# A change to a kernel

A Trainium2 kernel in Tile for eight cores. Each change is traced through the code before it is run; then its result is given, and at the end why.

## The reference

~~~python
import numpy as np
import jax
import jax.numpy as jnp
def _softmax(x, axis=-1):
    return jax.nn.softmax(x, axis=axis)
def _gelu(x):
    return jax.nn.gelu(x, approximate=True)
def _silu(x):
    return jax.nn.silu(x)
def _sigmoid(x):
    return jax.nn.sigmoid(x)
def _layernorm(x, axis=-1, eps=1e-05):
    m = jnp.mean(x, axis=axis, keepdims=True)
    v = jnp.var(x, axis=axis, keepdims=True)
    return (x - m) / jnp.sqrt(v + eps)
def _scatter_add(tgt, idx, src, axis=0):
    return tgt.at[idx].add(src)
def _segment_sum(src, seg, n):
    return jax.ops.segment_sum(src, seg, n)
kernel_name = 'mk_adaln_ffn_d1_seqx_r2_7ba202'
def setup_float32(seed: int=0):
    np.random.seed(seed)
    _w = jnp.asarray
    def _rec_inputs():
        import jax
        import jax.numpy as jnp
        _rk = jax.random.key(0)
        x = -0.0002071 + 1 * jax.random.normal(jax.random.fold_in(_rk, 1), (8, 512, 512), jnp.float32)
        _lenS = 512 - jax.random.randint(jax.random.fold_in(_rk, 7), (8,), 0, max(1, 512 // 4) + 1, jnp.int32)
        _lenS2 = 512 - jax.random.randint(jax.random.fold_in(_rk, 8), (8,), 0, max(1, 512 // 4) + 1, jnp.int32)
        cond_8 = jax.random.uniform(jax.random.fold_in(_rk, 11), (8, 8), jnp.float32, 0.0, 0.983423)
        return (x, cond_8)
    x, cond_8 = _rec_inputs()
    def _L0_cond_setup():
        import jax, jax.numpy as jnp
        import numpy as np
        R = 16
        ALPHA = 32.0
        SCALING = ALPHA / R
        key = jax.random.key(0)
        ks = jax.random.split(key, 6)
        B, T, C, O, E = (16, 750, 512, 512, 8)
        x = jax.random.normal(ks[0], (B, T, C), dtype=jnp.float32)
        w = jax.random.uniform(ks[1], (B, E), dtype=jnp.float32)
        W_base = jax.random.normal(ks[2], (O, C), dtype=jnp.float32) * 0.02
        b_base = jax.random.normal(ks[3], (O,), dtype=jnp.float32) * 0.02
        As = jax.random.normal(ks[4], (E, R, C), dtype=jnp.float32) * 0.02
        Bs = jax.random.normal(ks[5], (E, O, R), dtype=jnp.float32) * 0.02
        return {'x': x, 'w': w, 'W_base': W_base, 'b_base': b_base, 'As': As, 'Bs': Bs}
    _L0_cond_all = _L0_cond_setup()
    _L0_cond_in = {k: v for k, v in _L0_cond_all.items() if k in ('W_base', 'b_base', 'As', 'Bs')}
    del _L0_cond_all
    def _L0_ffn_setup():
        import jax, jax.numpy as jnp
        import numpy as np
        D_MODEL = 512
        D_FF = 2048
        N_EXPERTS = 8
        D_EXPERT = D_FF // N_EXPERTS
        TOP_K = 2
        LB_WEIGHT = 0.01
        B, S = (4, 1024)
        def _top_k_softmax(logits, k):
            vals, _ = jax.lax.top_k(logits, k)
            thresh = vals[..., -1:]
            masked = jnp.where(logits >= thresh, logits, -jnp.inf)
            return jax.nn.softmax(masked, axis=-1)
        key = jax.random.key(0)
        ks = jax.random.split(key, 8)
        x = jax.random.normal(ks[0], (B, S, D_MODEL), dtype=jnp.float32)
        w1 = jax.random.normal(ks[1], (N_EXPERTS, D_MODEL, D_EXPERT), dtype=jnp.float32) * (1.0 / np.sqrt(D_MODEL))
        b1 = jnp.zeros((N_EXPERTS, D_EXPERT), dtype=jnp.float32)
        w2 = jax.random.normal(ks[2], (N_EXPERTS, D_EXPERT, D_MODEL), dtype=jnp.float32) * (1.0 / np.sqrt(D_EXPERT))
        b2 = jnp.zeros((N_EXPERTS, D_MODEL), dtype=jnp.float32)
        centroids = jax.random.normal(ks[3], (N_EXPERTS, D_MODEL), dtype=jnp.float32) * 0.02
        w_route = jax.random.normal(ks[4], (N_EXPERTS, D_MODEL), dtype=jnp.float32) * (1.0 / np.sqrt(D_MODEL))
        return {'x': x, 'w1': w1, 'b1': b1, 'w2': w2, 'b2': b2, 'centroids': centroids, 'w_route': w_route}
    _L0_ffn_all = _L0_ffn_setup()
    _L0_ffn_in = {k: v for k, v in _L0_ffn_all.items() if k in ('w1', 'b1', 'w2', 'b2', 'centroids', 'w_route')}
    del _L0_ffn_all
    return {'x': x, 'cond_8': cond_8, 'L0_cond_W_base': _L0_cond_in['W_base'], 'L0_cond_b_base': _L0_cond_in['b_base'], 'L0_cond_As': _L0_cond_in['As'], 'L0_cond_Bs': _L0_cond_in['Bs'], 'L0_ffn_w1': _L0_ffn_in['w1'], 'L0_ffn_b1': _L0_ffn_in['b1'], 'L0_ffn_w2': _L0_ffn_in['w2'], 'L0_ffn_b2': _L0_ffn_in['b2'], 'L0_ffn_centroids': _L0_ffn_in['centroids'], 'L0_ffn_w_route': _L0_ffn_in['w_route']}
def reference_float32(x, cond_8, L0_cond_W_base, L0_cond_b_base, L0_cond_As, L0_cond_Bs, L0_ffn_w1, L0_ffn_b1, L0_ffn_w2, L0_ffn_b2, L0_ffn_centroids, L0_ffn_w_route):
    import jax
    import jax.numpy as jnp
    def _L0_cond_ref(x, w, W_base, b_base, As, Bs):
        import jax, jax.numpy as jnp
        import numpy as np
        R = 16
        ALPHA = 32.0
        SCALING = ALPHA / R
        out = jnp.einsum('btc,oc->bto', x, W_base) + b_base
        h = jnp.einsum('btc,erc->bter', x, As)
        lora = jnp.einsum('bter,eor,be->bto', h, Bs, w)
        return out + lora * SCALING
    def _L0_ffn_ref(x, w1, b1, w2, b2, centroids, w_route):
        import jax, jax.numpy as jnp
        import numpy as np
        D_MODEL = 512
        D_FF = 2048
        N_EXPERTS = 8
        D_EXPERT = D_FF // N_EXPERTS
        TOP_K = 2
        LB_WEIGHT = 0.01
        B, S = (4, 1024)
        def _top_k_softmax(logits, k):
            vals, _ = jax.lax.top_k(logits, k)
            thresh = vals[..., -1:]
            masked = jnp.where(logits >= thresh, logits, -jnp.inf)
            return jax.nn.softmax(masked, axis=-1)
        eps = 1e-12
        x_norm = x / jnp.maximum(jnp.linalg.norm(x, axis=-1, keepdims=True), eps)
        c_norm = centroids / jnp.maximum(jnp.linalg.norm(centroids, axis=-1, keepdims=True), eps)
        cos_scores = jnp.einsum('bsd,ed->bse', x_norm, c_norm)
        route_scores = jnp.einsum('bsd,ed->bse', x, w_route)
        logits = cos_scores + route_scores
        gates = _top_k_softmax(logits, TOP_K)
        h = jax.nn.gelu(jnp.einsum('bsd,edh->bseh', x, w1) + b1, approximate=False)
        expert_out = jnp.einsum('bseh,ehd->bsed', h, w2) + b2
        out = jnp.einsum('bse,bsed->bsd', gates, expert_out)
        return out
    x = x + _L0_ffn_ref(_L0_cond_ref(x, cond_8, L0_cond_W_base, L0_cond_b_base, L0_cond_As, L0_cond_Bs), L0_ffn_w1, L0_ffn_b1, L0_ffn_w2, L0_ffn_b2, L0_ffn_centroids, L0_ffn_w_route)
    return x
_drawn_inputs = setup_float32
def setup_float32(seed=0):
    import zlib
    import numpy as np
    out = dict(_drawn_inputs(seed))
    spreads = {'L0_ffn_b1': (0.0, 0.1), 'L0_ffn_b2': (0.0, 0.1)}
    factors = {}
    for name, (base, spread) in spreads.items():
        noise = np.random.default_rng([zlib.crc32(name.encode()), seed]).standard_normal(out[name].shape)
        drawn = base * np.exp(spread * noise) if base else spread * noise
        out[name] = jnp.asarray(drawn.astype(out[name].dtype))
    for name, factor in factors.items():
        out[name] = (out[name] * factor).astype(out[name].dtype)
    return out
def setup_inputs():
    return {k: jnp.asarray(v).astype(jnp.bfloat16) for k, v in setup_float32(0).items()}
def reference(**inputs):
    out = reference_float32(**{k: v.astype(jnp.float32) for k, v in inputs.items()})
    return jax.tree.map(lambda v: v.astype(jnp.bfloat16), out)
~~~

## The kernel

This version passes the check below.

~~~python
import concourse.bass as bass
from concourse import mybir
from concourse.libnrt import (
    PhysicalAddress,
    get_dma_mask_from_physical,
    logical_to_physical_core_id,
)
BF = mybir.dt.bfloat16
F32 = mybir.dt.float32
ALU = mybir.AluOpType
ACT = mybir.ActivationFunctionType
AX = mybir.AxisListType
def input_shard_spec():
    c = ("core_a", "core_b", "hbm")
    return {"x": (c, None, None), "cond_8": (c, None)}
def kernel(tc, ins, outs):
    nc = tc.nc
    out = outs[0]
    x_d = ins["x"]
    cond_d = ins["cond_8"]
    MT = mybir.EngineType
    with (
        tc.sbuf_pool(name="const", bufs=1) as cp,
        tc.tile_pool(name="dram", bufs=1, space=bass.MemoryType.DRAM) as dp,
        tc.psum_pool(name="psa", bufs=5) as psa,
        tc.psum_pool(name="pso", bufs=2) as pso,
        tc.psum_pool(name="pss", bufs=1) as pss,
    ):
        order = tc.manual_schedule(engines={MT.PE, MT.Activation, MT.DVE, MT.Pool, MT.SP})
        order.__enter__()
        x_sb = cp.tile([128, 4, 512], BF, name="x_sb")
        w_sb = cp.tile([128, 4, 512], BF, name="w_sb")
        a_sb = cp.tile([128, 512], BF, name="a_sb")
        b_sb = cp.tile([128, 8, 64], BF, name="b_sb")
        sm_sb = cp.tile([20, 128], BF, name="sm_sb")
        rw_sb = cp.tile([16, 512], BF, name="rw_sb")
        b2_sb = cp.tile([128, 512], BF, name="b2_sb")
        wc_sb = cp.tile([128, 1], BF, name="wc_sb")
        w1_sb = [cp.tile([128, 4, 256], BF, name=f"w1_{e}") for e in range(8)]
        w2_sb = [cp.tile([128, 2, 512], BF, name=f"w2_{e}") for e in range(8)]
        wview = ins["L0_cond_W_base"].rearrange("(k p) c -> p k c", p=128)
        xview = x_d[0].rearrange("(k p) c -> p k c", p=128)
        w1view = ins["L0_ffn_w1"].rearrange("e (k p) h -> e p k h", p=128)
        w2view = ins["L0_ffn_w2"].rearrange("e (k p) d -> e p k d", p=128)
        with nc.allow_non_contiguous_dma(reason="short runs of the low-rank factor"):
            nc.sync.dma_start(
                out=b_sb[:], in_=ins["L0_cond_Bs"].rearrange("e (p j) r -> p e (j r)", j=4)
            )
            nc.sync.dma_start(out=x_sb[:, 0:2], in_=xview[:, 0:2])
            nc.scalar.dma_start(
                out=wc_sb[:], in_=cond_d[0].unsqueeze(1).unsqueeze(2).to_broadcast([8, 16, 1])
            )
        nc.sync.dma_start(out=w_sb[:, 0:2], in_=wview[:, 0:2])
        nc.scalar.dma_start(out=sm_sb[0:4, :], in_=ins["L0_cond_b_base"].rearrange("(k p) -> k p", p=128))
        nc.sync.dma_start(out=a_sb[:], in_=ins["L0_cond_As"].rearrange("e r c -> (e r) c"))
        nc.sync.dma_start(out=w_sb[:, 2:4], in_=wview[:, 2:4])
        nc.sync.dma_start(out=x_sb[:, 2:4], in_=xview[:, 2:4])
        for e in range(8):
            nc.sync.dma_start(out=w1_sb[e][:], in_=w1view[e])
        for e in range(8):
            nc.sync.dma_start(out=w2_sb[e][:], in_=w2view[e])
        zero = cp.tile([128, 512], BF, name="zero")
        nc.vector.memset(zero[:], 0.0)
        warm = cp.tile([128, 1], BF, name="warm")
        nc.scalar.activation(warm[:], zero[:, 0:1], ACT.Gelu)
        ident = cp.tile([128, 128], BF, name="ident")
        nc.vector.memset(ident[:], 1.0)
        nc.gpsimd.affine_select(
            out=ident[:], in_=ident[:], pattern=[[-1, 128]], base=0, channel_multiplier=1,
            compare_op=ALU.is_equal, fill=0.0,
        )
        nc.vector.memset(b2_sb[:], 0.0)
        gT = cp.tile([128, 512], BF, name="gT")
        nc.vector.memset(gT[:], 0.0)
        mh = cp.tile([128, 4], F32, name="mh")
        nc.gpsimd.memset(mh[:], -0.5)
        ones = cp.tile([128, 1], BF, name="ones")
        nc.vector.memset(ones[:], 1.0)
        nc.gpsimd.dma_start(out=sm_sb[4:20, :], in_=ins["L0_ffn_b1"].rearrange("e (k p) -> (e k) p", p=128))
        nc.gpsimd.dma_start(out=rw_sb[0:8, :], in_=ins["L0_ffn_centroids"][:, :])
        nc.gpsimd.dma_start(out=rw_sb[8:16, :], in_=ins["L0_ffn_w_route"][:, :])
        nc.gpsimd.dma_start(out=b2_sb[0:8], in_=ins["L0_ffn_b2"][:, :])
        z_ps = pso.tile([128, 512], F32, name="z_ps", tag="o")
        for _ in range(6):
            nc.tensor.matmul(z_ps[:], lhsT=zero[:, 0:128], rhs=zero[:], start=True, stop=True)
        wc2 = cp.tile([128, 1], F32, name="wc2")
        nc.vector.tensor_scalar(wc2[:], wc_sb[:], 2.0, None, op0=ALU.mult)
        bt = cp.tile([128, 512], BF, name="bt")
        def btrans():
            bt_ps = psa.tile([128, 4, 128], BF, name="bt_ps", tag="a")
            bp = cp.tile([128, 4, 8, 16], BF, name="bp")
            nc.vector.tensor_copy(bp[:], b_sb.rearrange("p e (j r) -> p j e r", j=4))
            for j in range(4):
                nc.tensor.transpose(bt_ps[:, j], bp[:, j].rearrange("p e r -> p (e r)"), ident[:])
            btv = bt.rearrange("q (p j) -> q j p", j=4)
            nc.vector.tensor_scalar(btv[:, :, 0:64], bt_ps[:, :, 0:64], wc2[:], None, op0=ALU.mult)
            nc.scalar.activation(btv[:, :, 64:128], bt_ps[:, :, 64:128], ACT.Copy, scale=wc2[:])
        sm_c = cp.tile([128, 20], F32, name="sm_c")
        def bias_columns():
            sm_ps = pss.tile([128, 20], BF, name="sm_ps", tag="s")
            nc.tensor.transpose(sm_ps[:], sm_sb[:], ident[0:20, 0:20])
            nc.vector.tensor_copy(sm_c[:], sm_ps[:])
        weT = cp.tile([128, 4, 512], BF, name="weT")
        we = {}
        def weff_base(half):
            for c2 in range(2):
                we_ps = psa.tile([128, 2, 256], F32, name="we_ps", tag="a")
                we[half, c2] = we_ps
                for ci in range(2):
                    cs = slice((2 * c2 + ci) * 128, (2 * c2 + ci + 1) * 128)
                    for ki in range(2):
                        nc.tensor.matmul(
                            we_ps[:, ci, ki * 128:(ki + 1) * 128], lhsT=w_sb[:, 2 * half + ki, cs], rhs=ident[:],
                            start=(ci == 0 and ki == 0), stop=False,
                        )
        def weff_lora(half):
            for c2 in range(2):
                we_ps = we[half, c2]
                for ci in range(2):
                    cs = slice((2 * c2 + ci) * 128, (2 * c2 + ci + 1) * 128)
                    nc.tensor.matmul(
                        we_ps[:, ci], lhsT=a_sb[:, cs], rhs=bt[:, half * 256:(half + 1) * 256],
                        start=False, stop=(ci == 1),
                    )
                dst = weT[:, 2 * c2:2 * c2 + 2, half * 256:(half + 1) * 256]
                if c2:
                    nc.scalar.copy(dst, we_ps[:])
                else:
                    nc.vector.tensor_copy(dst, we_ps[:])
        xT = cp.tile([128, 4, 512], BF, name="xT")
        def xpose(q):
            for c2 in range(2):
                xt_ps = psa.tile([128, 2, 256], BF, name="xt_ps", tag="a")
                for ci in range(2):
                    for k in range(2):
                        nc.tensor.transpose(
                            xt_ps[:, ci, k * 128:(k + 1) * 128],
                            x_sb[:, 2 * q + k, (2 * c2 + ci) * 128:(2 * c2 + ci + 1) * 128], ident[:],
                        )
                dst = xT[:, 2 * c2:2 * c2 + 2, q * 256:(q + 1) * 256]
                if c2:
                    nc.scalar.copy(dst, xt_ps[:])
                else:
                    nc.vector.tensor_copy(dst, xt_ps[:])
        yT = cp.tile([128, 4, 512], BF, name="yT")
        sq = cp.tile([128, 4, 512], BF, name="sq")
        s2 = cp.tile([128, 2, 512], BF, name="s2")
        s1 = cp.tile([128, 512], BF, name="s1")
        def ymat(q, ocs):
            qs = slice(q * 256, (q + 1) * 256)
            for oc in ocs:
                y_ps = psa.tile([128, 256], F32, name="y_ps", tag="a")
                for cc in range(4):
                    nc.tensor.matmul(
                        y_ps[:], lhsT=weT[:, cc, oc * 128:(oc + 1) * 128], rhs=xT[:, cc, qs],
                        start=(cc == 0), stop=(cc == 3),
                    )
                if oc % 2:
                    nc.scalar.activation(yT[:, oc, qs], y_ps[:], ACT.Identity, bias=sm_c[:, oc:oc + 1])
                else:
                    nc.vector.tensor_scalar(yT[:, oc, qs], y_ps[:], sm_c[:, oc:oc + 1], None, op0=ALU.add)
        def squares(q):
            qs = slice(q * 256, (q + 1) * 256)
            nc.vector.tensor_tensor(sq[:, :, qs], yT[:, :, qs], yT[:, :, qs], op=ALU.mult)
            nc.vector.tensor_tensor(s2[:, :, qs], sq[:, 0:2, qs], sq[:, 2:4, qs], op=ALU.add)
            nc.vector.tensor_tensor(s1[:, qs], s2[:, 0, qs], s2[:, 1, qs], op=ALU.add)
        h = [cp.tile([128, 2, 512], BF, name=f"h{e}") for e in range(8)]
        def stage1(e, lo, hi):
            for hh in range(2):
                h_ps = psa.tile([128, hi - lo], F32, name="h_ps", tag="a")
                for oc in range(4):
                    nc.tensor.matmul(
                        h_ps[:], lhsT=w1_sb[e][:, oc, hh * 128:(hh + 1) * 128], rhs=yT[:, oc, lo:hi],
                        start=(oc == 0), stop=(oc == 3),
                    )
                nc.scalar.activation(
                    h[e][:, hh, lo:hi], h_ps[:], ACT.Gelu, bias=sm_c[:, 4 + 2 * e + hh:5 + 2 * e + hh]
                )
        btrans()
        xpose(0)
        weff_base(0)
        weff_lora(0)
        bias_columns()
        weff_base(1)
        ymat(0, (0,))
        weff_lora(1)
        ymat(0, (1,))
        xpose(1)
        sq16 = cp.tile([16, 512], F32, name="sq16")
        css = cp.tile([16, 1], F32, name="css")
        nc.scalar.activation(sq16[0:8, :], rw_sb[0:8, :], ACT.Square, accum_out=css[0:8, :])
        nc.gpsimd.tensor_scalar(css[0:8, :], css[0:8, :], 1e-24, None, op0=ALU.max)
        nc.gpsimd.tensor_tensor(css[0:8, :], css[0:8, :], mh[0:8, 0:1], op=ALU.pow)
        ymat(0, (2, 3))
        ymat(1, (0, 1))
        nc.vector.tensor_scalar(rw_sb[0:8, :], rw_sb[0:8, :], css[0:8, :], None, op0=ALU.mult)
        squares(0)
        ymat(1, (2, 3))
        rw_ps = pss.tile([128, 4, 16], BF, name="rw_ps", tag="s")
        for k in range(4):
            nc.tensor.transpose(rw_ps[:, k, :], rw_sb[:, k * 128:(k + 1) * 128], ident[0:16, 0:16])
        rwT = cp.tile([128, 4, 16], BF, name="rwT")
        nc.vector.tensor_copy(rwT[:], rw_ps[:])
        squares(1)
        stage1(0, 0, 256)
        stage1(1, 0, 256)
        lg_ps = pss.tile([128, 4, 17], F32, name="lg_ps", tag="s")
        for t in range(4):
            ts = slice(t * 128, (t + 1) * 128)
            for oc in range(4):
                nc.tensor.matmul(lg_ps[:, t, 0:16], lhsT=yT[:, oc, ts], rhs=rwT[:, oc], start=(oc == 0), stop=(oc == 3))
            nc.tensor.matmul(lg_ps[:, t, 16:17], lhsT=s1[:, ts], rhs=ones[:], start=True, stop=True)
        rn = cp.tile([128, 4, 1], F32, name="rn")
        nc.vector.tensor_scalar(rn[:], lg_ps[:, :, 16:17], 1e-24, None, op0=ALU.max)
        nc.gpsimd.tensor_tensor(rn[:, :, 0], rn[:, :, 0], mh[:], op=ALU.pow)
        lg = cp.tile([128, 4, 8], F32, name="lg")
        nc.vector.tensor_tensor(lg[:], lg_ps[:, :, 0:8], rn[:].to_broadcast([128, 4, 8]), op=ALU.mult)
        nc.vector.tensor_tensor(lg[:], lg[:], lg_ps[:, :, 8:16], op=ALU.add)
        srt = cp.tile([128, 4, 8], F32, name="srt")
        for t in range(4):
            nc.vector.max(srt[:, t, :], lg[:, t, :])
        dl = cp.tile([128, 4, 8], F32, name="dl")
        nc.vector.tensor_tensor(dl[:], lg[:], srt[:, :, 0:1].to_broadcast([128, 4, 8]), op=ALU.subtract)
        mk = cp.tile([128, 4, 8], F32, name="mk")
        nc.vector.tensor_tensor(mk[:], lg[:], srt[:, :, 1:2].to_broadcast([128, 4, 8]), op=ALU.is_ge)
        stage1(2, 0, 256)
        stage1(3, 0, 256)
        th = cp.tile([128, 4, 8], F32, name="th")
        nc.scalar.activation(th[:], dl[:], ACT.Tanh, scale=0.5)
        den = cp.tile([128, 4, 8], F32, name="den")
        nc.vector.tensor_scalar(den[:], th[:], -1.0, 1.0, op0=ALU.mult, op1=ALU.add)
        nc.vector.reciprocal(den[:], den[:])
        nc.vector.tensor_tensor(mk[:], mk[:], den[:], op=ALU.mult)
        ex = cp.tile([128, 4, 8], F32, name="ex")
        nc.vector.scalar_tensor_tensor(out=ex[:], in0=th[:], scalar=1.0, in1=mk[:], op0=ALU.add, op1=ALU.mult)
        sm = cp.tile([128, 4, 1], F32, name="sm")
        nc.vector.tensor_reduce(sm[:], ex[:], axis=AX.X, op=ALU.add)
        nc.vector.reciprocal(sm[:], sm[:])
        gate_b = cp.tile([128, 4, 8], BF, name="gate_b")
        nc.vector.tensor_tensor(gate_b[:], ex[:], sm[:].to_broadcast([128, 4, 8]), op=ALU.mult)
        for e in range(4, 7):
            stage1(e, 0, 256)
        gT_ps = pss.tile([8, 4, 128], BF, name="gT_ps", tag="s")
        for t in range(4):
            nc.tensor.transpose(gT_ps[:, t, :], gate_b[:, t, :], ident[:])
        nc.vector.tensor_copy(gT[0:8, :], gT_ps.rearrange("e t p -> e (t p)"))
        g_dram = dp.tile([8, 512], BF, name="g_dram")
        nc.sync.dma_start(out=g_dram[:], in_=gT[0:8, :])
        gb = cp.tile([128, 8, 512], BF, name="gb")
        for q in range(2):
            nc.sync.dma_start(
                out=gb[:, :, q * 256:(q + 1) * 256],
                in_=g_dram[:, q * 256:(q + 1) * 256].unsqueeze(0).to_broadcast([128, 8, 256]),
            )
        hg = [cp.tile([128, 2, 512], BF, name=f"hg{e}") for e in range(8)]
        def gated(q, e):
            qs = slice(q * 256, (q + 1) * 256)
            nc.vector.tensor_tensor(
                hg[e][:, :, qs], h[e][:, :, qs], gb[:, e, qs].unsqueeze(1).to_broadcast([128, 2, 256]), op=ALU.mult
            )
        pieces = [(0, 0, 512), (1, 0, 512), (2, 0, 256), (2, 256, 256), (3, 0, 128), (3, 128, 128), (3, 256, 128), (3, 384, 128)]
        stores = [(0, 0, 512), (1, 0, 512), (2, 0, 256), (2, 256, 256), (3, 0, 256), (3, 256, 256)]
        home = [next(j for j, (ts, ds, ns) in enumerate(stores) if ts == t and ds <= d < ds + ns) for t, d, n in pieces]
        ob = [cp.tile([128, n], BF, name=f"ob{j}") for j, (t, d, n) in enumerate(stores)]
        def part(i):
            t, d, n = pieces[i]
            return slice(d - stores[home[i]][1], d - stores[home[i]][1] + n)
        def stage2(i):
            t, d, n = pieces[i]
            ts = slice(t * 128, (t + 1) * 128)
            p = pso.tile([128, n], F32, name="o_ps", tag="o")
            for e in range(8):
                for hh in range(2):
                    nc.tensor.matmul(
                        p[:], lhsT=hg[e][:, hh, ts], rhs=w2_sb[e][:, hh, d:d + n],
                        start=(e == 0 and hh == 0), stop=(e == 7 and hh == 1),
                    )
                if e == 3:
                    nc.tensor.matmul(p[:], lhsT=gT[:, ts], rhs=b2_sb[:, d:d + n], start=False, stop=False)
            nc.vector.tensor_tensor(ob[home[i]][:, part(i)], p[:], x_sb[:, t, d:d + n], op=ALU.add)
        stage1(7, 0, 256)
        for e in range(6):
            stage1(e, 256, 512)
        for e in range(8):
            gated(0, e)
        stage2(0)
        for e in range(6):
            gated(1, e)
        stage2(1)
        for e in range(6, 8):
            stage1(e, 256, 512)
            gated(1, e)
        for i in range(2, len(pieces)):
            stage2(i)
        order.__exit__(None, None, None)
        last = len(pieces) - 1
        recv = [cp.tile([128, 8, n], BF, name=f"recv{j}") for j, (t, d, n) in enumerate(stores)]
        with tc.collective(
            replica_groups=[list(range(8))], shared_outs=[r[:] for r in recv], sems=len(pieces) + 1
        ) as cc:
            for arm in tc.SwitchCoreId([MT.Pool, MT.SP], n=512):
                rank = arm.logical % 8
                node = arm.node_id_4
                base = arm.logical - rank
                phys = [logical_to_physical_core_id(base + r, node, trn_type="TRN2") for r in range(8)]
                masks = [get_dma_mask_from_physical(phys[r], phys[0]) for r in range(8)]
                pops = [bin(m).count("1") for m in masks]
                if rank == 0:
                    cc.wait_entry_barrier(synchronizes=[r[:] for r in recv])
                    for j, (t, d, n) in enumerate(stores):
                        ts = slice(t * 128, (t + 1) * 128)
                        nc.sync.dma_start(out=out[0, ts, d:d + n], in_=ob[j][:])
                        for lo, hi in ((1, 4), (4, 8)) if j == home[last] else ((1, 8),):
                            for i in range(len(pieces)):
                                if home[i] == j and not (i < last and lo == 4):
                                    got = (lo, hi) if i == last else (1, 8)
                                    cc.wait_inc(
                                        cc.sems[i + (i == last and lo == 4)], sum(pops[slice(*got)]),
                                        acquire=[recv[j][:, slice(*got), part(i)]],
                                    )
                            nc.sync.dma_start(
                                out=out[lo:hi, ts, d:d + n].rearrange("r p d -> p r d"), in_=recv[j][:, lo:hi]
                            )
                else:
                    pa = PhysicalAddress.from_phys(phys[0], node_id=node)
                    for i in range(len(pieces)):
                        j = home[i]
                        cc.remote_dma(
                            recv[j][:, rank, part(i)], ob[j][:, part(i)],
                            remote_sem=cc.sems[i + (i == last and rank >= 4)],
                            pid=pa.pnc, routing_id=pa.rid, dma_engine_mask=masks[rank],
                        )
~~~

## The check

Each version is built for the chip and then run in the instruction-level simulator with its race detector on. The run must end, and the outputs must be finite and agree with the reference within bounds. A version can fail by a data race, a semaphore race, a deadlock, NaN or inf, wrong values, a read of memory that it has not written, or a refusal by the build. The simulator fills memory that was never written with NaN and refuses most reads of bytes that still belong to an earlier tile. Tile gives a tile its slot at its first write; tiles of one tag take their slots in the order in which the code first writes them, while other ready work may be reordered; a deadlock over slots is found when the kernel is built. The race detector takes semaphore waits and drains, with what follows from them, as order. Queue order serves between TensorE's matmuls and transposes, except in the row-tile case below; on another engine it does not order a compute instruction's write after an earlier compute instruction's read, whatever the distance. It also counts as data races, when nothing orders them, two engines on one PSUM bank and 32-partition quadrant, reads included; two matmuls from different row tiles of one tiling mode into one bank and quadrant; and two Pool instructions in which different Q7 cores both read or both write the same 16 partitions, the cores being counted from each operand's start partition. A wait on an engine's compute instruction covers its earlier compute instructions. Most reads of SBUF or PSUM bytes last written under another tensor's name are refused, padding included.

## Change 1, to the kernel above

~~~diff
--- before.py
+++ after.py
@@ -32,9 +32,12 @@
         w_sb = cp.tile([128, 4, 512], BF, name="w_sb")
         a_sb = cp.tile([128, 512], BF, name="a_sb")
         b_sb = cp.tile([128, 8, 64], BF, name="b_sb")
-        sm_sb = cp.tile([20, 128], BF, name="sm_sb")
+        zero = cp.tile([128, 512], BF, name="zero")
+        nc.vector.memset(zero[:], 0.0)
+        sm_sb = cp.tile([128, 128], BF, name="sm_sb")
+        nc.vector.memset(sm_sb[:], 0.0)
         rw_sb = cp.tile([16, 512], BF, name="rw_sb")
-        b2_sb = cp.tile([128, 512], BF, name="b2_sb")
+        b2_sb = cp.tile([128, 8, 512], BF, name="b2_sb")
         wc_sb = cp.tile([128, 1], BF, name="wc_sb")
         w1_sb = [cp.tile([128, 4, 256], BF, name=f"w1_{e}") for e in range(8)]
         w2_sb = [cp.tile([128, 2, 512], BF, name=f"w2_{e}") for e in range(8)]
@@ -57,10 +60,11 @@
         nc.sync.dma_start(out=x_sb[:, 2:4], in_=xview[:, 2:4])
         for e in range(8):
             nc.sync.dma_start(out=w1_sb[e][:], in_=w1view[e])
+        nc.sync.dma_start(
+            out=b2_sb[:], in_=ins["L0_ffn_b2"][:, :].unsqueeze(0).to_broadcast([128, 8, 512])
+        )
         for e in range(8):
             nc.sync.dma_start(out=w2_sb[e][:], in_=w2view[e])
-        zero = cp.tile([128, 512], BF, name="zero")
-        nc.vector.memset(zero[:], 0.0)
         warm = cp.tile([128, 1], BF, name="warm")
         nc.scalar.activation(warm[:], zero[:, 0:1], ACT.Gelu)
         ident = cp.tile([128, 128], BF, name="ident")
@@ -69,8 +73,9 @@
             out=ident[:], in_=ident[:], pattern=[[-1, 128]], base=0, channel_multiplier=1,
             compare_op=ALU.is_equal, fill=0.0,
         )
-        nc.vector.memset(b2_sb[:], 0.0)
-        gT = cp.tile([128, 512], BF, name="gT")
+        b2_rows = cp.tile([128, 512], BF, name="b2_rows")
+        nc.vector.memset(b2_rows[:], 0.0)
+        gT = cp.tile([128, 128], BF, name="gT")
         nc.vector.memset(gT[:], 0.0)
         mh = cp.tile([128, 4], F32, name="mh")
         nc.gpsimd.memset(mh[:], -0.5)
@@ -78,8 +83,8 @@
         nc.vector.memset(ones[:], 1.0)
         nc.gpsimd.dma_start(out=sm_sb[4:20, :], in_=ins["L0_ffn_b1"].rearrange("e (k p) -> (e k) p", p=128))
         nc.gpsimd.dma_start(out=rw_sb[0:8, :], in_=ins["L0_ffn_centroids"][:, :])
+        nc.gpsimd.dma_start(out=b2_rows[24:32, :], in_=ins["L0_ffn_b2"][:, :])
         nc.gpsimd.dma_start(out=rw_sb[8:16, :], in_=ins["L0_ffn_w_route"][:, :])
-        nc.gpsimd.dma_start(out=b2_sb[0:8], in_=ins["L0_ffn_b2"][:, :])
         z_ps = pso.tile([128, 512], F32, name="z_ps", tag="o")
         for _ in range(6):
             nc.tensor.matmul(z_ps[:], lhsT=zero[:, 0:128], rhs=zero[:], start=True, stop=True)
@@ -97,9 +102,9 @@
             nc.scalar.activation(btv[:, :, 64:128], bt_ps[:, :, 64:128], ACT.Copy, scale=wc2[:])
         sm_c = cp.tile([128, 20], F32, name="sm_c")
         def bias_columns():
-            sm_ps = pss.tile([128, 20], BF, name="sm_ps", tag="s")
-            nc.tensor.transpose(sm_ps[:], sm_sb[:], ident[0:20, 0:20])
-            nc.vector.tensor_copy(sm_c[:], sm_ps[:])
+            sm_ps = pss.tile([128, 128], BF, name="sm_ps", tag="s")
+            nc.tensor.transpose(sm_ps[:], sm_sb[:], ident[:])
+            nc.vector.tensor_copy(sm_c[:], sm_ps[:, 0:20])
         weT = cp.tile([128, 4, 512], BF, name="weT")
         we = {}
         def weff_base(half):
@@ -238,25 +243,35 @@
         nc.vector.reciprocal(sm[:], sm[:])
         gate_b = cp.tile([128, 4, 8], BF, name="gate_b")
         nc.vector.tensor_tensor(gate_b[:], ex[:], sm[:].to_broadcast([128, 4, 8]), op=ALU.mult)
+        gate = cp.tile([128, 4, 8], F32, name="gate")
+        nc.vector.tensor_tensor(gate[:], ex[:], sm[:].to_broadcast([128, 4, 8]), op=ALU.mult)
+        acc = [cp.tile([128, 512], F32, name=f"acc{t}") for t in range(3)]
+        def bias2(t, es):
+            for e in es:
+                nc.vector.scalar_tensor_tensor(
+                    out=acc[t][:], in0=b2_sb[:, e], scalar=gate[:, t, e:e + 1],
+                    in1=acc[t][:] if e else x_sb[:, t], op0=ALU.mult, op1=ALU.add,
+                )
         for e in range(4, 7):
             stage1(e, 0, 256)
-        gT_ps = pss.tile([8, 4, 128], BF, name="gT_ps", tag="s")
-        for t in range(4):
-            nc.tensor.transpose(gT_ps[:, t, :], gate_b[:, t, :], ident[:])
-        nc.vector.tensor_copy(gT[0:8, :], gT_ps.rearrange("e t p -> e (t p)"))
-        g_dram = dp.tile([8, 512], BF, name="g_dram")
-        nc.sync.dma_start(out=g_dram[:], in_=gT[0:8, :])
-        gb = cp.tile([128, 8, 512], BF, name="gb")
+        gT_ps = pss.tile([32, 128], BF, name="gT_ps", tag="s")
+        nc.tensor.transpose(gT_ps[:], gate_b[:].rearrange("p t e -> p (t e)"), ident[:])
+        nc.vector.tensor_copy(gT[0:32, :], gT_ps[:])
+        g_dram = dp.tile([4, 8, 128], BF, name="g_dram")
+        nc.sync.dma_start(out=g_dram[:].rearrange("t e p -> (t e) p"), in_=gT[0:32, :])
+        gb = cp.tile([128, 4, 8, 128], BF, name="gb")
         for q in range(2):
             nc.sync.dma_start(
-                out=gb[:, :, q * 256:(q + 1) * 256],
-                in_=g_dram[:, q * 256:(q + 1) * 256].unsqueeze(0).to_broadcast([128, 8, 256]),
+                out=gb[:, 2 * q:2 * q + 2],
+                in_=g_dram[2 * q:2 * q + 2].unsqueeze(0).to_broadcast([128, 2, 8, 128]),
             )
         hg = [cp.tile([128, 2, 512], BF, name=f"hg{e}") for e in range(8)]
         def gated(q, e):
             qs = slice(q * 256, (q + 1) * 256)
             nc.vector.tensor_tensor(
-                hg[e][:, :, qs], h[e][:, :, qs], gb[:, e, qs].unsqueeze(1).to_broadcast([128, 2, 256]), op=ALU.mult
+                hg[e][:, :, qs].rearrange("p h (t k) -> p h t k", t=2),
+                h[e][:, :, qs].rearrange("p h (t k) -> p h t k", t=2),
+                gb[:, 2 * q:2 * q + 2, e].unsqueeze(1).to_broadcast([128, 2, 2, 128]), op=ALU.mult,
             )
         pieces = [(0, 0, 512), (1, 0, 512), (2, 0, 256), (2, 256, 256), (3, 0, 128), (3, 128, 128), (3, 256, 128), (3, 384, 128)]
         stores = [(0, 0, 512), (1, 0, 512), (2, 0, 256), (2, 256, 256), (3, 0, 256), (3, 256, 256)]
@@ -275,21 +290,27 @@
                         p[:], lhsT=hg[e][:, hh, ts], rhs=w2_sb[e][:, hh, d:d + n],
                         start=(e == 0 and hh == 0), stop=(e == 7 and hh == 1),
                     )
-                if e == 3:
-                    nc.tensor.matmul(p[:], lhsT=gT[:, ts], rhs=b2_sb[:, d:d + n], start=False, stop=False)
-            nc.vector.tensor_tensor(ob[home[i]][:, part(i)], p[:], x_sb[:, t, d:d + n], op=ALU.add)
+                if t == 3 and e == 3:
+                    nc.tensor.matmul(p[:], lhsT=gT[:], rhs=b2_rows[:, d:d + n], start=False, stop=False)
+            nc.vector.tensor_tensor(ob[home[i]][:, part(i)], p[:], acc[t][:, d:d + n] if t < 3 else x_sb[:, 3, d:d + n], op=ALU.add)
+        bias2(0, range(8))
+        bias2(1, range(3))
         stage1(7, 0, 256)
         for e in range(6):
             stage1(e, 256, 512)
         for e in range(8):
             gated(0, e)
+        bias2(1, range(3, 8))
         stage2(0)
         for e in range(6):
             gated(1, e)
+        bias2(2, range(0, 3))
         stage2(1)
         for e in range(6, 8):
             stage1(e, 256, 512)
             gated(1, e)
+            bias2(2, range(3 * e - 15, 3 * e - 15 + 2))
+        bias2(2, (7,))
         for i in range(2, len(pieces)):
             stage2(i)
         order.__exit__(None, None, None)
~~~

### Trace

1. Hunks in order.
- `zero` and its memset move up. `sm_sb` grows from 20 to 128 partitions, with a VectorE memset. `b2_sb` becomes [128, 8, 512].
- A new SP load broadcasts `L0_ffn_b2` into `b2_sb`, between the `w1` and `w2` loads.
- `b2_rows` [128, 512] is new: memset, then rows 24:32 loaded from the Pool queue. `gT` shrinks to [128, 128].
- `sm_ps` becomes [128, 128], tag "s"; columns 0:20 are copied out.
- New `gate` (F32), `acc[0..2]` (F32) and `bias2`. `gT_ps` is [32, 128], `g_dram` [4, 8, 128], `gb` [128, 4, 8, 128]. `gated` uses 4-D views.
- `stage2` keeps the bias matmul only for t == 3 and adds `acc[t]` for t < 3. `bias2` calls are spread through the VectorE stream.

2. Who writes `sm_sb` before the transpose? `nc.vector.memset(sm_sb[:], 0.0)` covers 128 partitions; the scalar-queue DMA writes rows 0:4 and the Pool-queue DMA rows 4:20. The memset comes first in the code, so Tile's write-after-write dependency makes both DMAs wait. The memset has no input, so no cycle arises. Rows 20:128 are zeros rather than NaN. The output is 128 bf16 = 256 bytes, inside one 2 KiB bank. `sm_c[:]` takes `sm_ps[:, 0:20]`, 20 columns each side. This closes.

3. Is the `b2_sb` load legal and complete? The source [8, 512] becomes [1, 8, 512], broadcast to [128, 8, 512]; the destination is the whole tile. A source may repeat, by the Trainium skill's page on DMA. Every byte read by `in0=b2_sb[:, e]` is written under that name. The load reads only an input and writes a tile that nothing touched before, so no data wait can block SP there.

4. `b2_rows` and `gT` for tile 3. `gT_ps` is the transpose of `gate_b` as [128, 32], so row 8t + e holds gate (t, e) over the 128 tokens of tile t. Tile 3 occupies rows 24 to 31. `b2_rows[24:32, :]` holds b2[0..7], all other rows are zero from the memset. The matmul contracts all 128 partitions: rows 0:24 of `gT` hold other tiles' gates but meet zeros, and rows 32:128 of `gT` are zero from its own memset. The result is the sum of gate[3, e]·b2[e]. The four pieces with t == 3 each get it once, at e == 3, with `start=False` inside an open group. This closes with correct values.

5. `g_dram` and `gb`. Writing "(t e) p" from `gT[0:32, :]` puts element (t, e, p) at row 8t + e, matching the layout above. The two loads cover t = 0, 1 and then t = 2, 3, so all of `gb` is written. Both wait through Tile on the store into `g_dram`.

6. Do the `gated` operands fit? `hg[e][:, :, qs]` viewed as [128, 2, 2, 128] keeps token order: t is the 128-token half. `gb[:, 2*q:2*q+2, e]` is [128, 2, 128]; after `unsqueeze(1)` and the broadcast its free pairs are (0, 2), (1024, 2), (1, 128). That is three free pairs. The skill's page on the engine's operands gives the two-tensor layout three 3-D patterns, and its SBUF page counts partitions apart from the step pairs, so three fit. For q = 1, e = 7: tiles 2 and 3, expert 7, tokens 256:512. Correct.

7. Is `scalar_tensor_tensor` legal? Inputs are `b2_sb[:, e]` (bf16), a [128, 1] F32 pointer scalar and `acc[t]` or `x_sb[:, t]`, all in SBUF starting at partition 0, so no quadrant mismatch arises. Successive calls on one `acc[t]` read what the previous one wrote; Tile tracks that dependence and places its semaphore. At e = 0 `in1` is `x_sb[:, t]`, so `acc` is never read unwritten.

8. Which experts does each `bias2` sequence cover? For t = 0: `range(8)`, all once. For t = 1: `range(3)`, then `range(3, 8)`, all once, before `stage2(1)`. For t = 2: `range(0, 3)` gives 0, 1, 2. Then `bias2(2, range(3 * e - 15, 3 * e - 15 + 2))` in the loop over e in (6, 7):
- e = 6: 3·6 − 15 = 3, so `range(3, 5)` gives 3, 4.
- e = 7: 3·7 − 15 = 6, so `range(6, 8)` gives 6, 7.
- after the loop: `bias2(2, (7,))` gives 7 again.
The list is 0, 1, 2, 3, 4, 6, 7, 7. Expert 5 is missing and expert 7 is added twice.

9. Does anything restore expert 5 for tile 2? In `stage2`, the bias matmul sits under `if t == 3 and e == 3`, so pieces 2 and 3 (both t = 2) get no bias from TensorE. Their last add takes `acc[t][:, d:d + n]` alone. Hence output tokens 256:384 on every core are off by gate7·b2[7] − gate5·b2[5].

10. Is the difference large enough? The masked gates are nonzero only for the top two experts. A token outside both 5 and 7 is unaffected, but with eight experts roughly four in ten tokens pick at least one. `L0_ffn_b2` is 0.1 times a standard normal, not zero, so for a token with a gate near 0.5 the typical shift is 0.05, and with a large gate and a tail value about 0.3. Outputs are near unit scale, where bf16 rounding is some thousandths. Over the whole output the relative error in norm is about 0.018, by one quarter of tokens times four tenths times a mean square near 0.003. The bounds are not printed, so a very loose norm bound could let it through; an elementwise bound of ordinary size would not.

11. Remaining places. VectorE order: the `bias2` calls need `gate`, produced earlier on VectorE, and the `b2_sb` load, which waits on no computed data, so no cycle forms. `acc[2]` is finished before `stage2(2)`. SBUF growth is about 14 KiB on a total of around 165 KiB against about 208 KiB, far from the limit. PSUM tags and their order of first writes are unchanged; `gT_ps` stays within one bank.

12. Weighing. Memory, ordering and operands all close. One fault remains, certain on every schedule: the stride in `3 * e - 15` skips expert 5 and doubles expert 7 for tile 2, giving finite numbers. The forecast is wrong values, with the unseen tolerance the only doubt.

Verdict before the run: it gives wrong values (chance of passing: 6 in 100).

### Result

The version gave wrong values.

~~~text
AssertionError: relative error 2.023336e-02 > 2e-2
assert 0.02023336174196344 < 0.02
~~~

## Trying a fix

Steps 8 and 9 already found this fault: for tile 2 expert 5 is skipped and expert 7 added twice. The assertion's relative error 2.023336e-02 against 2e-2 fits the 0.018 estimated in step 10. A repair has to cover experts 3 to 7 once each; the range in the loop over e is the slip.

~~~diff
--- before.py
+++ after.py
@@ -310,5 +310,5 @@
             stage1(e, 256, 512)
             gated(1, e)
-            bias2(2, range(3 * e - 15, 3 * e - 15 + 2))
+            bias2(2, range(2 * e - 9, 2 * e - 7))
         bias2(2, (7,))
         for i in range(2, len(pieces)):
~~~

With e = 6 the range gives 3, 4 and with e = 7 it gives 5, 6; the call after the loop adds 7, so tile 2 receives every expert once. The number, size and order of instructions stay as they were, and no allocation changes. The remaining risk is a second, smaller error hidden behind the first; the trace closes it, and the measured error is near the one predicted for this fault alone. Chance of passing: 93 in 100.

The patched version passed the check.

The run confirms that `range(2 * e - 9, 2 * e - 7)` cures the fault, though the patched version was not run on a chip. It adds no order and gives up no part of the change: the interleaving of `bias2` with `stage1` and `gated` stays. The run shows only that the remaining error is inside the bound, not its size. The code shows no other range with this slip.

## Why change 1 failed

The deciding rule comes from the reference's `einsum('bse,bsed->bsd', gates, expert_out)`, in which `expert_out` contains `b2`: each expert's bias enters a token once, times its gate. Before the change one matmul over the eight rows of `gT` and `b2_sb` summed all experts, so no list of indices could skip one. The wrong index is in the program itself, so a chip would compute the same wrong sum.

The trace in hindsight. Step 8 decided it by running the loop for e = 6 and e = 7, and step 9 closed the escape through the bias matmul. Step 10 has two wrong numbers. "roughly four in ten tokens" is 13/28, about 0.46, if expert pairs are equally likely. "about 0.018" does not follow from its own factors: the root of 0.25 · 0.4 · 0.003 is 0.0173; with 13/28 it is about 0.0187. All of these lie below the bound of 2e-2, so the estimate alone would not have forecast a failure; rounding adds to the measured figure by an amount that no printed run separates. Step 11's "about 14 KiB" recounts to 13.375 KiB, and its "around 165 KiB" to about 160 KiB from the tile shapes; neither changes its conclusion. The patched version's pass bears out that no second fault was hidden from the check.

To carry over. When an accumulation over experts is split into several calls placed through the instruction stream, list the indices of every call per tile and check that each expert appears exactly once. Where the error touches only one tile in four, set its estimated norm beside the bound, since it can fall close to it.
